# A change to a kernel

A Trainium2 kernel in Tile for eight cores. Each change is traced through the code before it is run; then its result is given, and at the end why.

## The inputs

From the reference program:

~~~python
kernel_name = 'mk_adj_resnorm_d2_adj_r2_18570c'
_drawn_inputs = setup_float32
def setup_float32(seed: int=0):
    np.random.seed(seed)
    _w = jnp.asarray
    def _rec_inputs():
        import jax
        import jax.numpy as jnp
        _gk = jax.random.key(0)
        x = -0.0005207 + 1.001 * jax.random.normal(jax.random.fold_in(_gk, 1), (4096, 128), jnp.float32)
        _a = jax.random.bernoulli(jax.random.fold_in(_gk, 2), 0.00390625, (4096, 4096))
        _a = jnp.logical_or(_a, jnp.swapaxes(_a, -1, -2))
        _a = jnp.logical_or(_a, jnp.eye(4096, dtype=bool))
        _af = _a.astype(jnp.float32)
        _af = _af * jax.random.uniform(jax.random.fold_in(_gk, 3), (4096, 4096), jnp.float32, 0.05, 5.41998)
        adj = _af
        return (x, adj)
    x, adj = _rec_inputs()
    def _L0_gnn_setup():
        import jax, jax.numpy as jnp
        import numpy as np
        N = 4096
        C = 128
        key = jax.random.key(0)
        k1, k2, k3 = jax.random.split(key, 3)
        x = jax.random.normal(k1, (N, C), dtype=jnp.float32)
        evals = jax.random.uniform(k2, (N,), dtype=jnp.float32)
        evecs = jax.random.normal(k3, (N, N), dtype=jnp.float32)
        t = jnp.ones((1,), dtype=jnp.float32)
        return {'x': x, 'evals': evals, 'evecs': evecs, 't': t}
    _L0_gnn_all = _L0_gnn_setup()
    _L0_gnn_in = {k: v for k, v in _L0_gnn_all.items() if k in ('evals', 't')}
    del _L0_gnn_all
    def _L1_gnn_setup():
        import jax, jax.numpy as jnp
        import numpy as np
        key = jax.random.key(0)
        k1, k2, k3, k4 = jax.random.split(key, 4)
        N, H = (4096, 128)
        inputs = jax.random.normal(k1, (N, H), dtype=jnp.float32)
        adj = jax.random.uniform(k2, (N, N), dtype=jnp.float32)
        W = jax.random.normal(k3, (H, H), dtype=jnp.float32)
        b = jax.random.normal(k4, (H,), dtype=jnpp.float32) if False else jax.random.normal(k4, (H,), dtype=jnp.float32)
        return {'inputs': inputs, 'adj': adj, 'W': W, 'b': b}
    _L1_gnn_all = _L1_gnn_setup()
    _L1_gnn_in = {k: v for k, v in _L1_gnn_all.items() if k in ('W', 'b')}
    del _L1_gnn_all
    return {'x': x, 'adj': adj, 'L0_gnn_evals': _L0_gnn_in['evals'], 'L0_gnn_t': _L0_gnn_in['t'], 'L1_gnn_W': _L1_gnn_in['W'], 'L1_gnn_b': _L1_gnn_in['b']}
def setup_float32(seed=0):
    import zlib
    import numpy as np
    out = dict(_drawn_inputs(seed))
    spreads = {}
    factors = {}
    for name, (base, spread) in spreads.items():
        noise = np.random.default_rng([zlib.crc32(name.encode()), seed]).standard_normal(out[name].shape)
        drawn = base * np.exp(spread * noise) if base else spread * noise
        out[name] = jnp.asarray(drawn.astype(out[name].dtype))
    for name, factor in factors.items():
        out[name] = (out[name] * factor).astype(out[name].dtype)
    return out
def setup_inputs():
    return {k: jnp.asarray(v).astype(jnp.bfloat16) for k, v in setup_float32(0).items()}
~~~

## The kernel

This version passes the check below.

~~~python
import concourse.bass as bass
from concourse import mybir
G = [list(range(8))]
BF = mybir.dt.bfloat16
F32 = mybir.dt.float32
F32R = mybir.dt.float32r
ALU = mybir.AluOpType
ACTF = mybir.ActivationFunctionType
ENG = mybir.EngineType
def input_shard_spec():
    return {
        "adj": (None, ("core_a", "core_b", "hbm")),
        "L0_gnn_evals": (("core_a", "core_b", "hbm"),),
    }
def kernel(tc, ins, outs):
    nc = tc.nc
    with (
        tc.sbuf_pool(name="sb", bufs=1) as sb,
        tc.psum_pool(name="pmm", bufs=6) as pmm,
        tc.psum_pool(name="prd", bufs=2) as prd,
    ):
        r1 = [sb.tile([128, 9, 129], BF, name=f"r1_{i}") for i in range(4)]
        r2 = [sb.tile([128, 8, 128], BF, name=f"r2_{i}") for i in range(3)]
        r2 += [sb.tile([128, 8, 64], BF, name=f"r2_{i}") for i in (3, 4)]
        og = [sb.tile([128, 8, 2, 128], BF, name="og_0")]
        og += [sb.tile([64, 8, 2, 128], BF, name=f"og_{i}") for i in (1, 2)]
        outs_all = [t[:, 0:8, :] for t in r1] + [t[:] for t in r2 + og]
        with tc.collective(replica_groups=G, shared_outs=outs_all, sems=15) as cc:
            with tc.manual_schedule(engines={ENG.PE, ENG.SP, ENG.Pool, ENG.DVE, ENG.Activation}):
                body(nc, tc, cc, sb, pmm, prd, r1, r2, og, ins, outs[0])
def body(nc, tc, cc, sb, pmm, prd, r1, r2, og, ins, out):
    x, adj, ev, t_in = ins["x"], ins["adj"], ins["L0_gnn_evals"], ins["L0_gnn_t"]
    W, b = ins["L1_gnn_W"], ins["L1_gnn_b"]
    ones = sb.tile([128, 128], BF, name="ones")
    ident = sb.tile([128, 128], BF, name="ident")
    ident32 = sb.tile([128, 128], F32R, name="ident32")
    nc.vector.memset(ones[:], 1.0)
    x_sb = [sb.tile([128, 512], BF, name=f"x{j}") for j in range(8)]
    A = [sb.tile([128, 4, 512], BF, name=f"A{j}") for j in range(8)]
    def load_x(j, eng):
        eng.dma_start(
            out=x_sb[j][:], in_=x[j * 512 : (j + 1) * 512, :].rearrange("(p i) c -> p (i c)", p=128)
        )
    def load_a(j, i0, i1, eng):
        eng.dma_start(
            out=A[j][:, i0:i1, :],
            in_=adj[j * 512 : (j + 1) * 512, :].rearrange("(p i) k -> p i k", p=128)[:, i0:i1, :],
        )
    load_a(0, 0, 1, nc.sync)
    load_x(0, nc.scalar)
    load_a(0, 1, 2, nc.sync)
    load_a(0, 2, 4, nc.sync)
    load_x(1, nc.scalar)
    load_a(1, 0, 2, nc.sync)
    load_a(1, 2, 4, nc.sync)
    ev_sb = sb.tile([128, 4], BF, name="ev_sb")
    t_sb = sb.tile([128, 1], BF, name="t_sb")
    for j in range(2, 8):
        load_x(j, nc.sync)
        load_a(j, 0, 2, nc.sync)
        if j < 7:
            load_a(j, 2, 4, nc.sync)
        else:
            load_a(j, 2, 3, nc.sync)
            load_a(j, 3, 4, nc.sync)
    nc.gpsimd.affine_select(
        out=ident[:], in_=ones[:], compare_op=ALU.is_equal, fill=0.0, base=0,
        pattern=[[-1, 128]], channel_multiplier=1,
    )
    nc.gpsimd.tensor_copy(ident32[:], ident[:])
    nc.gpsimd.dma_start(out=ev_sb[:], in_=ev[:].rearrange("(p k) -> p k", p=128))
    nc.gpsimd.dma_start(out=t_sb[:], in_=t_in[:].unsqueeze(0).to_broadcast([128, 1]))
    W_sb = sb.tile([128, 128], BF, name="W_sb")
    b_sb = sb.tile([128, 128], BF, name="b_sb")
    xo = sb.tile([128, 4, 128], BF, name="xo")
    pid = nc.sync.partition_id()
    nc.sync.dma_start(
        out=xo[:].rearrange("p i c -> p (i c)"),
        in_=x[bass.ds(pid * 512, 512), :].rearrange("(p i) c -> p (i c)", p=128),
    )
    nc.sync.dma_start(out=W_sb[:], in_=W[:, :])
    nc.sync.dma_start(out=b_sb[:], in_=b[:].unsqueeze(0).to_broadcast([128, 128]))
    nt = sb.tile([128, 1], F32, name="nt")
    coef = sb.tile([128, 4], F32, name="coef")
    mhalf = sb.tile([128, 1], F32, name="mhalf")
    nc.vector.memset(mhalf[:], -0.5)
    for i in range(4):
        nc.vector.memset(r1[i][:, 8, 128:129], 1.0)
    AT = [sb.tile([128, 4, 2, 4, 128, 2], BF, name=f"AT{j}") for j in range(2)]
    y = [sb.tile([128, 129], BF, name=f"y{k}") for k in range(4)]
    for k in range(4):
        nc.vector.memset(y[k][:, 128:129], 1.0)
    warm = pmm.tile([128, 128], F32, name="mm")
    for _ in range(18):
        nc.tensor.matmul(warm[:], lhsT=ones[:], rhs=ones[:], start=True, stop=True)
    xs = [prd.tile([128, 2, 128], F32, name="rd") for _ in range(2)]
    def p1(j, i):
        Av = A[j][:].rearrange("p i (q four) -> p i four q", four=4)
        for kt in (0, 2, 1, 3):
            nc.tensor.matmul(
                xs[kt % 2][:, kt // 2, :], lhsT=Av[:, i, kt, :], rhs=x_sb[j][:, i * 128 : (i + 1) * 128],
                start=(j == 0 and i == 0 and kt < 2), stop=(j == 7 and i == 3), skip_group_check=True,
            )
    def tpose(j, ih, eng):
        Av = A[j][:].bitcast(F32R).rearrange("p i (q h) -> p i h q", h=2)
        tp = pmm.tile([128, 2, 2, 128], F32R, name="mm")
        for i2 in range(2):
            for h in range(2):
                nc.tensor.transpose(tp[:, h, i2, :], Av[:, 2 * ih + i2, h, :], ident32[:])
        dst = AT[j // 4][:, j % 4, :, 2 * ih : 2 * ih + 2, :, :].rearrange("p h i n two -> p h (i n two)")
        src = tp[:].bitcast(BF).rearrange("p h i n -> p h (i n)")
        if eng == 0:
            nc.vector.tensor_copy(dst, src)
        else:
            nc.scalar.copy(dst, src)
    for j in range(8):
        for ih in range(2):
            p1(j, 2 * ih)
            if (j, ih) == (7, 1):
                break
            p1(j, 2 * ih + 1)
            if j < 7:
                tpose(j, ih, ih)
        if j == 3:
            nc.vector.tensor_scalar(out=nt[:], in0=t_sb[:], scalar1=1e-8, scalar2=-1.0, op0=ALU.max, op1=ALU.mult)
            nc.scalar.activation(coef[:], ev_sb[:], ACTF.Exp, scale=nt[:, 0:1])
    p1(7, 3)
    for q in range(2):
        nc.vector.tensor_scalar(
            out=y[2 * q][:, 0:128], in0=xs[0][:, q, :], scalar1=coef[:, 2 * q : 2 * q + 1], scalar2=None, op0=ALU.mult
        )
        nc.scalar.activation(y[2 * q + 1][:, 0:128], xs[1][:, q, :], ACTF.Copy, scale=coef[:, 2 * q + 1 : 2 * q + 2])
    tpose(7, 0, 0)
    tpose(7, 1, 1)
    for i in range(4):
        nc.gpsimd.tensor_copy(r1[i][:, 8, 0:128], xo[:, i, :])
    s1 = [sb.tile([128, 8, 129], BF, name=f"s1_{i}") for i in range(4)]
    def p2(i, js):
        for j0, j1 in js:
            mp = pmm.tile([128, 3, 129], F32, name="mm")
            for j in range(j0, j1):
                for kt in range(4):
                    nc.tensor.matmul(
                        mp[:, j - j0, :], lhsT=AT[j // 4][:, j % 4, kt // 2, i, :, kt % 2], rhs=y[kt][:],
                        start=(kt == 0), stop=(kt == 3),
                    )
            nc.scalar.copy(s1[i][:, j0:j1, :], mp[:, 0 : j1 - j0, :])
    sems = list(cc.sems)
    sem_n = [0]
    def send(dst, src, **kw):
        sem = sems[sem_n[0]]
        sem_n[0] += 1
        inc = cc.remote_dma_broadcast_einops(dst, src, remote_sem=sem, **kw)
        cc.wait_inc(sem, inc, acquire=[dst])
    def send1(i):
        send(r1[i][:, 0:8, :], s1[i][:], rearrange="R p S f -> S p R f")
    x1 = [sb.tile([128, 128], BF, name=f"x1_{i}") for i in range(4)]
    x1T = [sb.tile([128, 128], BF, name=f"x1T_{i}") for i in range(4)]
    rdeg = [sb.tile([128, 1], F32, name=f"rdeg{i}") for i in range(4)]
    ddeg = [sb.tile([128, 128], BF, name=f"ddeg{i}") for i in range(4)]
    def red1_pe(i):
        v = prd.tile([128, 129], F32, name="rd")
        for r in range(9):
            nc.tensor.matmul(v[:], lhsT=ident[:], rhs=r1[i][:, r, :], start=(r == 0), stop=(r == 8))
        return v
    def red1_dve(i):
        v = sb.tile([128, 129], F32, name=f"v{i}")
        nc.vector.tensor_reduce(
            out=v[:], in_=r1[i][:].rearrange("p r c -> p c r"), axis=mybir.AxisListType.X, op=ALU.add
        )
        return v
    mva = [sb.tile([128, 2], F32, name=f"mva{i}") for i in range(4)]
    rsa = [sb.tile([128, 1], F32, name=f"rsa{i}") for i in range(4)]
    dg = [sb.tile([128, 1], F32, name=f"dg{i}") for i in range(4)]
    def lnstats(h, mv, rs, tag):
        st = sb.tile([128, 6], F32, name=f"st{tag}")
        nc.vector.bn_stats(out=st[:], in_=h)
        nc.vector.bn_aggr(out=mv[:], in_=st[:])
        nc.gpsimd.tensor_scalar(out=rs[:], in0=mv[:, 1:2], scalar1=1e-5, scalar2=None, op0=ALU.add)
        nc.gpsimd.tensor_tensor(out=rs[:], in0=rs[:], in1=mhalf[:], op=ALU.pow)
    def ln1_stats(i, v):
        lnstats(v[:, 0:128], mva[i], rsa[i], f"a{i}")
        if i < 2:
            nc.vector.reciprocal(out=rdeg[i][:], in_=v[:, 128:129])
        else:
            nc.vector.tensor_copy(dg[i][:], v[:, 128:129])
    def ln1_apply(i, v):
        nc.vector.tensor_scalar(
            out=x1[i][:], in0=v[:, 0:128], scalar1=mva[i][:, 0:1], scalar2=rsa[i][:, 0:1],
            op0=ALU.subtract, op1=ALU.mult,
        )
        if i < 2:
            nc.scalar.activation(ddeg[i][:], ident[:], ACTF.Copy, scale=v[:, 128:129])
    H = [(0, 3), (3, 6), (6, 8)]
    p2(0, H)
    send1(0)
    p2(1, H)
    send1(1)
    p2(2, H)
    v0 = red1_dve(0)
    ln1_stats(0, v0)
    send1(2)
    v1 = red1_dve(1)
    p2(3, H)
    ln1_apply(0, v0)
    ln1_stats(1, v1)
    send1(3)
    v2 = red1_dve(2)
    ln1_apply(1, v1)
    acc = {}
    s2 = [sb.tile([128, 8, 128], BF, name=f"s2_{i}") for i in range(3)]
    s2 += [sb.tile([128, 8, 64], BF, name=f"s2_{i}") for i in (3, 4)]
    def p3(i, kts):
        if i not in acc:
            acc[i] = [pmm.tile([128, 4, 128], F32, name="mm") for _ in range(2)]
        for h in range(2):
            for kt in kts:
                cols = AT[h][:, :, kt // 2, i, :, kt % 2] if i < 2 else AT[h][:, :, kt // 2, 2:4, 0:64, kt % 2]
                nc.tensor.matmul(acc[i][h][:], lhsT=x1[kt][:], rhs=cols, start=(kt == 0), stop=(kt == 3))
    def fin3(i):
        nc.vector.tensor_copy(s2[i][:, 0:4, :], acc[i][0][:])
        nc.scalar.copy(s2[i][:, 4:8, :], acc[i][1][:])
        send(r2[i][:], s2[i][:], rearrange="R p S f -> S p R f")
    def p3_last(g):
        for h in range(2):
            a = pmm.tile([128, 4, 64], F32, name="mm")
            for kt in range(4):
                nc.tensor.matmul(
                    a[:], lhsT=x1[kt][:], rhs=AT[h][:, :, kt // 2, 2 + g, 64:128, kt % 2],
                    start=(kt == 0), stop=(kt == 3),
                )
            if h == 0:
                nc.vector.tensor_copy(s2[3 + g][:, 0:4, :], a[:])
            else:
                nc.scalar.copy(s2[3 + g][:, 4:8, :], a[:])
        send(r2[3 + g][:], s2[3 + g][:], rearrange="R p S f -> S p R f")
    xr = [x1[0], x1[1]] + [sb.tile([128, 128], BF, name=f"xr_{i}") for i in (2, 3)]
    dn = [sb.tile([128, 1], F32, name=f"dn{i}") for i in range(4)]
    def tr(i):
        tp = prd.tile([128, 128], BF, name="rd")
        nc.tensor.transpose(tp[:], x1[i][:], ident[:])
        if i < 2:
            nc.scalar.copy(x1T[i][:], tp[:])
        else:
            for q in range(2):
                nc.scalar.copy(x1T[2 + q][:, (i - 2) * 64 : (i - 1) * 64], tp[:, q * 64 : (q + 1) * 64])
    def regroup(i):
        for q in range(2):
            src, dst = slice(q * 64, (q + 1) * 64), slice((i - 2) * 64, (i - 1) * 64)
            nc.sync.dma_start(out=xr[2 + q][dst, :], in_=x1[i][src, :])
    def regroup_deg(i):
        for q in range(2):
            src, dst = slice(q * 64, (q + 1) * 64), slice((i - 2) * 64, (i - 1) * 64)
            nc.sync.dma_start(out=dn[2 + q][dst, :], in_=dg[i][src, :])
    def dprep(i):
        nc.vector.reciprocal(out=rdeg[i][:], in_=dn[i][:])
        nc.scalar.activation(ddeg[i][:], ident[:], ACTF.Copy, scale=dn[i][:, 0:1])
    for i in range(3):
        p3(i, [0])
    tr(0)
    ln1_stats(2, v2)
    for i in range(2):
        p3(i, [1])
    v3 = red1_pe(3)
    p3(2, [1])
    tr(1)
    regroup_deg(2)
    ln1_apply(2, v2)
    regroup(2)
    ln1_stats(3, v3)
    regroup_deg(3)
    for i in range(3):
        p3(i, [2])
    ln1_apply(3, v3)
    regroup(3)
    tr(2)
    for i in range(3):
        p3(i, [3])
        fin3(i)
    tr(3)
    dprep(2)
    dprep(3)
    p3_last(0)
    p3_last(1)
    o = [sb.tile([128, 128], BF, name=f"o{i}") for i in range(4)]
    hs = [sb.tile([128, 128], F32, name=f"h{i}") for i in range(4)]
    mvb = [sb.tile([128, 2], F32, name=f"mvb{i}") for i in range(4)]
    rsb = [sb.tile([128, 1], F32, name=f"rsb{i}") for i in range(4)]
    def zmm(i):
        z = pmm.tile([128, 128], F32, name="mm")
        nc.tensor.matmul(z[:], lhsT=x1T[i][:], rhs=W_sb[:], start=True, stop=False, skip_group_check=True)
        nc.tensor.matmul(z[:], lhsT=ddeg[i][:], rhs=b_sb[:], start=False, stop=False, skip_group_check=True)
        if i < 3:
            for r in range(8):
                nc.tensor.matmul(
                    z[:], lhsT=r2[i][:, r, :], rhs=W_sb[:], start=False, stop=(r == 7), skip_group_check=True
                )
        else:
            for g in range(2):
                for r in range(8):
                    nc.tensor.matmul(
                        z[g * 64 : (g + 1) * 64, :], lhsT=r2[3 + g][:, r, :], rhs=W_sb[:],
                        start=False, stop=(r == 7), skip_group_check=True,
                    )
        nc.scalar.activation(hs[i][:], z[:], ACTF.Tanh, scale=rdeg[i][:, 0:1])
    def stats(i):
        nc.vector.tensor_tensor(out=hs[i][:], in0=hs[i][:], in1=xr[i][:], op=ALU.add)
        lnstats(hs[i][:], mvb[i], rsb[i], f"b{i}")
    def apply(i):
        nc.vector.tensor_scalar(
            out=o[i][:], in0=hs[i][:], scalar1=mvb[i][:, 0:1], scalar2=rsb[i][:, 0:1], op0=ALU.subtract, op1=ALU.mult
        )
        if i < 2:
            send(og[0][:, :, i, :], o[i][:], repeat="R p f -> S p R f")
            if i == 1:
                nc.sync.dma_start(
                    out=out[:, :].rearrange("(r p h i) c -> h p r i c", r=8, p=128, h=2)[0], in_=og[0][:]
                )
        else:
            for i2 in range(2):
                send(og[i - 1][:, :, i2, :], o[i][i2 * 64 : (i2 + 1) * 64, :], repeat="R p f -> S p R f")
            nc.sync.dma_start(
                out=out[:, :].rearrange("(r q n h i) c -> q h n r i c", r=8, q=2, n=64, h=2)[i - 2, 1],
                in_=og[i - 1][:],
            )
    zmm(0)
    zmm(1)
    stats(0)
    zmm(2)
    stats(1)
    apply(0)
    zmm(3)
    stats(2)
    apply(1)
    stats(3)
    apply(2)
    apply(3)
~~~

## The check

Each version is built for the chip and then run in the instruction-level simulator with its race detector on. The run must end, and the outputs must be finite and agree with the reference within bounds. A version can fail by a data race, a semaphore race, a deadlock, NaN or inf, wrong values, a read of memory that it has not written, or a refusal by the build. The simulator fills memory that was never written with NaN and refuses most reads of bytes that still belong to an earlier tile. Tile gives a tile its slot at its first write; tiles of one tag take their slots in the order in which the code first writes them, while other ready work may be reordered; a deadlock over slots is found when the kernel is built.

## Change 1, to the kernel above

~~~diff
--- before.py
+++ after.py
@@ -20,12 +20,10 @@
         tc.psum_pool(name="prd", bufs=2) as prd,
     ):
         r1 = [sb.tile([128, 9, 129], BF, name=f"r1_{i}") for i in range(4)]
-        r2 = [sb.tile([128, 8, 128], BF, name=f"r2_{i}") for i in range(3)]
-        r2 += [sb.tile([128, 8, 64], BF, name=f"r2_{i}") for i in (3, 4)]
-        og = [sb.tile([128, 8, 2, 128], BF, name="og_0")]
-        og += [sb.tile([64, 8, 2, 128], BF, name=f"og_{i}") for i in (1, 2)]
+        r2 = [sb.tile([128, 8, 2, 64], BF, name=f"r2_{i}") for i in range(4)]
+        og = [sb.tile([64, 8, 2, 128], BF, name=f"og_{i}") for i in range(4)]
         outs_all = [t[:, 0:8, :] for t in r1] + [t[:] for t in r2 + og]
-        with tc.collective(replica_groups=G, shared_outs=outs_all, sems=15) as cc:
+        with tc.collective(replica_groups=G, shared_outs=outs_all, sems=17) as cc:
             with tc.manual_schedule(engines={ENG.PE, ENG.SP, ENG.Pool, ENG.DVE, ENG.Activation}):
                 body(nc, tc, cc, sb, pmm, prd, r1, r2, og, ins, outs[0])
 def body(nc, tc, cc, sb, pmm, prd, r1, r2, og, ins, out):
@@ -154,7 +152,11 @@
         cc.wait_inc(sem, inc, acquire=[dst])
     def send1(i):
         send(r1[i][:, 0:8, :], s1[i][:], rearrange="R p S f -> S p R f")
-    x1 = [sb.tile([128, 128], BF, name=f"x1_{i}") for i in range(4)]
+    x1d = [sb.tile([128, 130], BF, name=f"x1_{i}") for i in range(4)]
+    xd = [sb.tile([128, 130], BF, name=f"xd_{i}") for i in range(4)]
+    x1 = [t[:, 0:128] for t in x1d]
+    xr = [t[:, 0:128] for t in xd]
+    dn = [t[:, 128:130].bitcast(F32) for t in xd]
     x1T = [sb.tile([128, 128], BF, name=f"x1T_{i}") for i in range(4)]
     rdeg = [sb.tile([128, 1], F32, name=f"rdeg{i}") for i in range(4)]
     ddeg = [sb.tile([128, 128], BF, name=f"ddeg{i}") for i in range(4)]
@@ -171,7 +173,6 @@
         return v
     mva = [sb.tile([128, 2], F32, name=f"mva{i}") for i in range(4)]
     rsa = [sb.tile([128, 1], F32, name=f"rsa{i}") for i in range(4)]
-    dg = [sb.tile([128, 1], F32, name=f"dg{i}") for i in range(4)]
     def lnstats(h, mv, rs, tag):
         st = sb.tile([128, 6], F32, name=f"st{tag}")
         nc.vector.bn_stats(out=st[:], in_=h)
@@ -180,17 +181,15 @@
         nc.gpsimd.tensor_tensor(out=rs[:], in0=rs[:], in1=mhalf[:], op=ALU.pow)
     def ln1_stats(i, v):
         lnstats(v[:, 0:128], mva[i], rsa[i], f"a{i}")
-        if i < 2:
-            nc.vector.reciprocal(out=rdeg[i][:], in_=v[:, 128:129])
-        else:
-            nc.vector.tensor_copy(dg[i][:], v[:, 128:129])
+        nc.vector.tensor_copy(x1d[i][:, 128:130].bitcast(F32), v[:, 128:129])
     def ln1_apply(i, v):
         nc.vector.tensor_scalar(
-            out=x1[i][:], in0=v[:, 0:128], scalar1=mva[i][:, 0:1], scalar2=rsa[i][:, 0:1],
+            out=x1[i], in0=v[:, 0:128], scalar1=mva[i][:, 0:1], scalar2=rsa[i][:, 0:1],
             op0=ALU.subtract, op1=ALU.mult,
         )
-        if i < 2:
-            nc.scalar.activation(ddeg[i][:], ident[:], ACTF.Copy, scale=v[:, 128:129])
+        for nh in range(2):
+            src, dst = slice(nh * 64, (nh + 1) * 64), slice(i % 2 * 64, (i % 2 + 1) * 64)
+            nc.sync.dma_start(out=xd[i // 2 * 2 + nh][dst, :], in_=x1d[i][src, :])
     H = [(0, 3), (3, 6), (6, 8)]
     p2(0, H)
     send1(0)
@@ -208,53 +207,43 @@
     v2 = red1_dve(2)
     ln1_apply(1, v1)
     acc = {}
-    s2 = [sb.tile([128, 8, 128], BF, name=f"s2_{i}") for i in range(3)]
-    s2 += [sb.tile([128, 8, 64], BF, name=f"s2_{i}") for i in (3, 4)]
+    s2 = [sb.tile([128, 8, 2, 64], BF, name=f"s2_{i}") for i in range(4)]
     def p3(i, kts):
         if i not in acc:
-            acc[i] = [pmm.tile([128, 4, 128], F32, name="mm") for _ in range(2)]
+            acc[i] = [pmm.tile([128, 4, 2, 64], F32, name="mm") for _ in range(2)]
         for h in range(2):
             for kt in kts:
-                cols = AT[h][:, :, kt // 2, i, :, kt % 2] if i < 2 else AT[h][:, :, kt // 2, 2:4, 0:64, kt % 2]
-                nc.tensor.matmul(acc[i][h][:], lhsT=x1[kt][:], rhs=cols, start=(kt == 0), stop=(kt == 3))
+                ih, nh = i // 2, i % 2
+                nc.tensor.matmul(
+                    acc[i][h][:], lhsT=x1[kt],
+                    rhs=AT[h][:, :, kt // 2, 2 * ih : 2 * ih + 2, 64 * nh : 64 * nh + 64, kt % 2],
+                    start=(kt == 0), stop=(kt == 3),
+                )
     def fin3(i):
-        nc.vector.tensor_copy(s2[i][:, 0:4, :], acc[i][0][:])
-        nc.scalar.copy(s2[i][:, 4:8, :], acc[i][1][:])
-        send(r2[i][:], s2[i][:], rearrange="R p S f -> S p R f")
+        nc.vector.tensor_copy(s2[i][:, 0:4, :, :], acc[i][0][:])
+        nc.scalar.copy(s2[i][:, 4:8, :, :], acc[i][1][:])
+        send(r2[i][:], s2[i][:], rearrange="R p S i f -> S p R i f")
     def p3_last(g):
         for h in range(2):
             a = pmm.tile([128, 4, 64], F32, name="mm")
             for kt in range(4):
                 nc.tensor.matmul(
-                    a[:], lhsT=x1[kt][:], rhs=AT[h][:, :, kt // 2, 2 + g, 64:128, kt % 2],
+                    a[:], lhsT=x1[kt], rhs=AT[h][:, :, kt // 2, 2 + g, 64:128, kt % 2],
                     start=(kt == 0), stop=(kt == 3),
                 )
-            if h == 0:
-                nc.vector.tensor_copy(s2[3 + g][:, 0:4, :], a[:])
+            if h == 0 and g == 0:
+                nc.vector.tensor_copy(s2[3][:, 0:4, g, :], a[:])
             else:
-                nc.scalar.copy(s2[3 + g][:, 4:8, :], a[:])
-        send(r2[3 + g][:], s2[3 + g][:], rearrange="R p S f -> S p R f")
-    xr = [x1[0], x1[1]] + [sb.tile([128, 128], BF, name=f"xr_{i}") for i in (2, 3)]
-    dn = [sb.tile([128, 1], F32, name=f"dn{i}") for i in range(4)]
+                nc.scalar.copy(s2[3][:, 4 * h : 4 * h + 4, g, :], a[:])
+        send(r2[3][:, :, g, :], s2[3][:, :, g, :], rearrange="R p S f -> S p R f")
     def tr(i):
         tp = prd.tile([128, 128], BF, name="rd")
-        nc.tensor.transpose(tp[:], x1[i][:], ident[:])
-        if i < 2:
-            nc.scalar.copy(x1T[i][:], tp[:])
-        else:
-            for q in range(2):
-                nc.scalar.copy(x1T[2 + q][:, (i - 2) * 64 : (i - 1) * 64], tp[:, q * 64 : (q + 1) * 64])
-    def regroup(i):
-        for q in range(2):
-            src, dst = slice(q * 64, (q + 1) * 64), slice((i - 2) * 64, (i - 1) * 64)
-            nc.sync.dma_start(out=xr[2 + q][dst, :], in_=x1[i][src, :])
-    def regroup_deg(i):
-        for q in range(2):
-            src, dst = slice(q * 64, (q + 1) * 64), slice((i - 2) * 64, (i - 1) * 64)
-            nc.sync.dma_start(out=dn[2 + q][dst, :], in_=dg[i][src, :])
+        nc.tensor.transpose(tp[:], x1[i], ident[:])
+        for nh in range(2):
+            nc.scalar.copy(x1T[i // 2 * 2 + nh][:, i % 2 * 64 : (i % 2 + 1) * 64], tp[:, nh * 64 : (nh + 1) * 64])
     def dprep(i):
-        nc.vector.reciprocal(out=rdeg[i][:], in_=dn[i][:])
-        nc.scalar.activation(ddeg[i][:], ident[:], ACTF.Copy, scale=dn[i][:, 0:1])
+        nc.vector.reciprocal(out=rdeg[i][:], in_=dn[i])
+        nc.scalar.activation(ddeg[i][:], ident[:], ACTF.Copy, scale=dn[i])
     for i in range(3):
         p3(i, [0])
     tr(0)
@@ -264,74 +253,64 @@
     v3 = red1_pe(3)
     p3(2, [1])
     tr(1)
-    regroup_deg(2)
     ln1_apply(2, v2)
-    regroup(2)
     ln1_stats(3, v3)
-    regroup_deg(3)
     for i in range(3):
         p3(i, [2])
+    dprep(0)
     ln1_apply(3, v3)
-    regroup(3)
     tr(2)
     for i in range(3):
         p3(i, [3])
+        if i == 0:
+            dprep(1)
         fin3(i)
     tr(3)
-    dprep(2)
-    dprep(3)
     p3_last(0)
-    p3_last(1)
     o = [sb.tile([128, 128], BF, name=f"o{i}") for i in range(4)]
     hs = [sb.tile([128, 128], F32, name=f"h{i}") for i in range(4)]
     mvb = [sb.tile([128, 2], F32, name=f"mvb{i}") for i in range(4)]
     rsb = [sb.tile([128, 1], F32, name=f"rsb{i}") for i in range(4)]
     def zmm(i):
         z = pmm.tile([128, 128], F32, name="mm")
-        nc.tensor.matmul(z[:], lhsT=x1T[i][:], rhs=W_sb[:], start=True, stop=False, skip_group_check=True)
-        nc.tensor.matmul(z[:], lhsT=ddeg[i][:], rhs=b_sb[:], start=False, stop=False, skip_group_check=True)
-        if i < 3:
-            for r in range(8):
-                nc.tensor.matmul(
-                    z[:], lhsT=r2[i][:, r, :], rhs=W_sb[:], start=False, stop=(r == 7), skip_group_check=True
-                )
-        else:
-            for g in range(2):
-                for r in range(8):
-                    nc.tensor.matmul(
-                        z[g * 64 : (g + 1) * 64, :], lhsT=r2[3 + g][:, r, :], rhs=W_sb[:],
-                        start=False, stop=(r == 7), skip_group_check=True,
-                    )
+        nc.tensor.matmul(z[:], lhsT=x1T[i][:], rhs=W_sb[:], start=True, stop=False)
+        nc.tensor.matmul(z[:], lhsT=ddeg[i][:], rhs=b_sb[:], start=False, stop=False)
+        for r in range(8):
+            nc.tensor.matmul(
+                z[:], lhsT=r2[i][:, r, :, :].rearrange("p i f -> p (i f)"), rhs=W_sb[:], start=False, stop=(r == 7)
+            )
         nc.scalar.activation(hs[i][:], z[:], ACTF.Tanh, scale=rdeg[i][:, 0:1])
+    def add(i):
+        nc.vector.tensor_tensor(out=hs[i][:], in0=hs[i][:], in1=xr[i], op=ALU.add)
     def stats(i):
-        nc.vector.tensor_tensor(out=hs[i][:], in0=hs[i][:], in1=xr[i][:], op=ALU.add)
         lnstats(hs[i][:], mvb[i], rsb[i], f"b{i}")
+    rows = out[:, :].rearrange("(r nh n ih i2) c -> ih nh n r i2 c", r=8, nh=2, n=64, ih=2)
     def apply(i):
         nc.vector.tensor_scalar(
             out=o[i][:], in0=hs[i][:], scalar1=mvb[i][:, 0:1], scalar2=rsb[i][:, 0:1], op0=ALU.subtract, op1=ALU.mult
         )
-        if i < 2:
-            send(og[0][:, :, i, :], o[i][:], repeat="R p f -> S p R f")
-            if i == 1:
-                nc.sync.dma_start(
-                    out=out[:, :].rearrange("(r p h i) c -> h p r i c", r=8, p=128, h=2)[0], in_=og[0][:]
-                )
-        else:
-            for i2 in range(2):
-                send(og[i - 1][:, :, i2, :], o[i][i2 * 64 : (i2 + 1) * 64, :], repeat="R p f -> S p R f")
-            nc.sync.dma_start(
-                out=out[:, :].rearrange("(r q n h i) c -> q h n r i c", r=8, q=2, n=64, h=2)[i - 2, 1],
-                in_=og[i - 1][:],
-            )
+        for i2 in range(2):
+            send(og[i][:, :, i2, :], o[i][i2 * 64 : (i2 + 1) * 64, :], repeat="R p f -> S p R f")
     zmm(0)
+    p3_last(1)
+    add(0)
+    stats(0)
+    dprep(2)
     zmm(1)
-    stats(0)
+    dprep(3)
+    apply(0)
     zmm(2)
+    add(1)
     stats(1)
-    apply(0)
     zmm(3)
+    add(2)
     stats(2)
+    add(3)
     apply(1)
     stats(3)
     apply(2)
     apply(3)
+    for arm in tc.SwitchCoreId([ENG.SP], n=256):
+        if arm.logical % 8 == 0:
+            for i in range(4):
+                nc.sync.dma_start(out=rows[i // 2, i % 2], in_=og[i][:])
~~~

### Trace

1. Hunks in order.
 - `r2` becomes four `[128, 8, 2, 64]` tiles, `og` four `[64, 8, 2, 128]` tiles, and `sems` goes from 15 to 17.
 - `x1`, `xr` and `dn` become views of new 130-column tiles `x1d` and `xd`. `dg` goes.
 - `ln1_stats` writes the degree into `x1d[i][:, 128:130]` for every i. `ln1_apply` adds two SP DMAs into `xd`.
 - `s2`, `p3`, `fin3` and `p3_last` regroup rows. `tr` splits every block. `regroup` and `regroup_deg` go. `dprep` serves all four i.
 - `dprep`, `p3_last(1)` and `add` are reordered. `zmm` is uniform. `apply` sends two halves for each i.
 - The stores move to the end, into `tc.SwitchCoreId`, for arms with `arm.logical % 8 == 0`.

2. Does the semaphore list run out? `send1` takes 0 to 3, `fin3` for i = 0..2 takes 4 to 6, and `p3_last` for g = 0, 1 takes 7 and 8. `apply` takes two for each of four i, which is 9 to 16. That makes 17, each index used once, so no two transfers share a count.

3. Are the degree bytes aligned and written? A row of `x1d` is 260 bytes, and column 128 starts at byte 256, a multiple of 4. The bitcast view is `[128, 1]` fp32 with a row step of 65 words. The writer is `nc.vector.tensor_copy(x1d[i][:, 128:130].bitcast(F32), v[:, 128:129])`, and `ln1_apply(i)` writes columns 0:128. Each `ln1_stats(i)` precedes its `ln1_apply(i)`, whose DMAs read all 130 columns. The source rows are fully written.

4. Is every row of `xd` written before it is read? The destination is `xd[i // 2 * 2 + nh][dst, :]`.
 - i=0: rows 0:64 of xd0 and xd1. i=1: rows 64:128 of xd0 and xd1.
 - i=2: rows 0:64 of xd2 and xd3. i=3: rows 64:128 of xd2 and xd3.
 
 All four tiles are filled. `dprep(0)` comes after `ln1_apply(1)`, and `dprep(1)` later still. `dprep(2)` and `dprep(3)` come after `ln1_apply(3)`. `add(i)` reads `xr[i]` later. These are ordinary tile accesses, so Tile orders the DMA against its reader. A DMA between partition ranges through dim 0 is legal.

5. Do the rows agree across uses? `AT[..., i, n, two]` stands for row 4n+i of block j.
 - `p3(0)`: ih=0, nh=0. `p3(1)`: ih=0, nh=1. `p3(2)`: ih=1, nh=0.
 - `p3_last(g)` takes `2 + g, 64:128`, which is ih=1, nh=1, the missing quarter.
 
 The order inside a group is (i2, f), so `zmm` places partition i2*64+f. `xd` places x1[2ih+i2] rows nh*64+f at i2*64+f. `tr` writes `x1T[i // 2 * 2 + nh]` at columns `i % 2 * 64` onward, the same order. The store uses `(r nh n ih i2)`: row = 512r + 256nh + 4n + 2ih + i2. With n = f this is 4(64nh+f)+2ih+i2, which matches. The three terms of `z` and the residual refer to the same rows.

6. Shapes in `p3`: the rhs is `[128, 4, 2, 64]`, 512 moving columns, and `acc` is 512 fp32, one 2 KiB bank. `fin3` copies halves of S: 0:4 from h=0, 4:8 from h=1. In `p3_last`, `4 * h : 4 * h + 4` for (g=1, h=0) is 0:4 on ACT, and (g=0, h=0) is 0:4 on DVE. For h=1 it is 4:8. All of `s2[3]` is written: g=0 before its send, g=1 before its own. The second write touches other bytes than the first send reads.

7. Does `zmm` still accumulate properly without `skip_group_check`? Every matmul now writes all of `z[:]`, with `start=True` once and `stop` at r=7. There is one group in its bank, so no zero region of another group is cleared. The lhsT merges (i f), contiguous, into 128 columns.

8. Can PSUM slots deadlock? For tag "mm", six `acc` tiles fill the pool. Then come two `a` of `p3_last(0)`, `z0`, two `a` of `p3_last(1)`, and z1 to z3. The first `a` needs `acc[0]` released by `fin3(0)`. On DVE `fin3(0)` stands behind `dprep(1)`, which needs the xd1 DMAs of `ln1_apply(0)` and `(1)`. Those depend only on r1[0] and r1[1], so the chain ends. For tag "rd": xs0, xs1, tp0, v3, tp1, tp2, tp3. If `tr(2)` gets v3's slot it needs `ln1_apply(3)`, which waits on Pool's `rsa[3]` and on `dprep(0)` ahead of it on DVE. Neither waits for `tr(2)`.

9. Can cores wait on each other in a ring? `zmm(0)` now precedes `p3_last(1)` on PE, and it needs r2[0] from all cores. Every core's `fin3(0)` comes earlier in its own program and waits for no `zmm`. Thus `zmm(0)` proceeds, then `p3_last(1)` sends. `zmm(3)` needs only those. The added SP DMAs of `ln1_apply(0)` stand before `send1(3)`. They need r1[0] only, plus DVE's `red1_dve(1)` ahead of the apply, hence sends 0 and 1, both issued earlier everywhere. For `ln1_apply(1)`, `red1_dve(2)` needs send 2, also earlier. No cycle, whichever queue issues the sends.

10. PSUM collisions: `fin3` lets DVE and ACT read different tiles, so different banks. `tr` copies twice on ACT alone. `v3` is read by DVE alone. `p3_last` uses one reader per tile. Two live tiles never share a bank.

11. Operand legality: `dn[i]` is an SBUF `[128, 1]` fp32 pointer for ACT's scale and an input for DVE's reciprocal. `add` has two SBUF inputs, both starting at partition 0. No GpSimd operand is in PSUM. The SBUF total stays far below the limit: A and AT take 64 KiB, and r1, r2, og, s1 and s2 about 50 KiB.

12. Does the last store read landed data? Each `send` issues `cc.wait_inc(sem, inc, acquire=[dst])` for its slice of `og[i]`, both slices for each i, before the switch. The DMA then reads `og[i][:]`, so both acquires cover it. The four stores cover (ih, nh) = (0,0), (0,1), (1,0), (1,1), which is the whole output, all r included.

13. Is the output of the other seven cores missed? Each core formerly wrote all of `out`, and now only the core with logical % 8 == 0 does. If `out` is one buffer or the check reads the leader's copy, the result is complete. If every core's own copy is compared, seven hold NaN. The printed lines do not show which, and the Trainium skill does not say. How the switch carries the pending waits is also not printed.

14. Weighing: indices, row order, semaphores, slots and cross-core order all close. The riskiest new access is the degree read by `dprep` through `dn`, closed by `nc.sync.dma_start(out=xd[i // 2 * 2 + nh][dst, :], in_=x1d[i][src, :])`, which fills both halves first. The remaining doubt is the leader-only store, which would show as unwritten output. The forecast is a pass.

Verdict before the run: it passes the check (chance of passing: 72 in 100).

### Result

The version passed the check.

## Why change 1 passed

A near version read memory that it had not written, or went out of bounds:

~~~text
concourse.bass_interp.WorkerFailure: Worker process crashed during simulation: 2 (exit code 1), 3 (exit code 1), 4 (exit code 1), 6 (exit code 1), 7 (exit code 1), 8 (exit code 1)
Worker 2 raised RuntimeError: Attempt to read data for sbuf tensor og_0_112 (id: 15) accessed memory that's uninitialized
(The other workers' errors are in this exception's `raised`, and on stderr.)
~~~

From that version to this one (the hunks that bear on the fault; 8 others are left out):

~~~diff
--- before.py
+++ after.py
@@ -24,10 +21,8 @@
     ):
         r1 = [sb.tile([128, 9, 129], BF, name=f"r1_{i}") for i in range(4)]
-        r2 = [sb.tile([128, 8, 128], BF, name=f"r2_{i}") for i in range(3)]
-        r2 += [sb.tile([128, 8, 64], BF, name=f"r2_{i}") for i in (3, 4)]
-        og = [sb.tile([128, 8, 2, 128], BF, name="og_0")]
-        og += [sb.tile([64, 8, 2, 128], BF, name=f"og_{i}") for i in (1, 2)]
+        r2 = [sb.tile([128, 8, 2, 64], BF, name=f"r2_{i}") for i in range(4)]
+        og = [sb.tile([64, 8, 2, 128], BF, name=f"og_{i}") for i in range(4)]
         outs_all = [t[:, 0:8, :] for t in r1] + [t[:] for t in r2 + og]
-        with tc.collective(replica_groups=G, shared_outs=outs_all, sems=15) as cc:
+        with tc.collective(replica_groups=G, shared_outs=outs_all, sems=17) as cc:
             with tc.manual_schedule(engines={ENG.PE, ENG.SP, ENG.Pool, ENG.DVE, ENG.Activation}):
                 body(nc, tc, cc, sb, pmm, prd, r1, r2, og, ins, outs[0])
@@ -292,68 +274,43 @@
     def zmm(i):
         z = pmm.tile([128, 128], F32, name="mm")
-        nc.tensor.matmul(z[:], lhsT=x1T[i][:], rhs=W_sb[:], start=True, stop=False, skip_group_check=True)
-        nc.tensor.matmul(z[:], lhsT=ddeg[i][:], rhs=b_sb[:], start=False, stop=False, skip_group_check=True)
-        if i < 3:
-            for r in range(8):
-                nc.tensor.matmul(
-                    z[:], lhsT=r2[i][:, r, :], rhs=W_sb[:], start=False, stop=(r == 7), skip_group_check=True
-                )
-        else:
-            for g in range(2):
-                for r in range(8):
-                    nc.tensor.matmul(
-                        z[g * 64 : (g + 1) * 64, :], lhsT=r2[3 + g][:, r, :], rhs=W_sb[:],
-                        start=False, stop=(r == 7), skip_group_check=True,
-                    )
+        nc.tensor.matmul(z[:], lhsT=x1T[i][:], rhs=W_sb[:], start=True, stop=False)
+        nc.tensor.matmul(z[:], lhsT=ddeg[i][:], rhs=b_sb[:], start=False, stop=False)
+        for r in range(8):
+            nc.tensor.matmul(
+                z[:], lhsT=r2[i][:, r, :, :].rearrange("p i f -> p (i f)"), rhs=W_sb[:], start=False, stop=(r == 7)
+            )
         nc.scalar.activation(hs[i][:], z[:], ACTF.Tanh, scale=rdeg[i][:, 0:1])
+    def add(i):
+        nc.vector.tensor_tensor(out=hs[i][:], in0=hs[i][:], in1=xr[i], op=ALU.add)
     def stats(i):
-        nc.vector.tensor_tensor(out=hs[i][:], in0=hs[i][:], in1=xr[i][:], op=ALU.add)
         lnstats(hs[i][:], mvb[i], rsb[i], f"b{i}")
-    def gather(dst, pieces):
-        sem = sems[sem_n[0]]
-        sem_n[0] += 1
-        for arm in tc.SwitchCoreId([ENG.Pool], n=256):
-            node = arm.node_id_4
-            rank = arm.logical % CHIP
-            phys = [
-                logical_to_physical_core_id(arm.logical - rank + r, node, trn_type="TRN2") for r in range(CHIP)
-            ]
-            root = PhysicalAddress.from_phys(phys[0], node_id=node)
-            masks = [get_dma_mask_from_physical(p, phys[0]) for p in phys]
-            for at, src in pieces:
-                cc.remote_dma(
-                    at(rank), src, remote_sem=sem, pid=root.pnc, routing_id=root.rid, dma_engine_mask=masks[rank]
-                )
-            if rank == 0:
-                cc.wait_inc(sem, len(pieces) * sum(m.bit_count() for m in masks), acquire=[dst[:]])
+    rows = out[:, :].rearrange("(r nh n ih i2) c -> ih nh n r i2 c", r=8, nh=2, n=64, ih=2)
     def apply(i):
         nc.vector.tensor_scalar(
             out=o[i][:], in0=hs[i][:], scalar1=mvb[i][:, 0:1], scalar2=rsb[i][:, 0:1], op0=ALU.subtract, op1=ALU.mult
         )
-        if i < 2:
-            gather(og[0], [(lambda r: og[0][:, r, i, :], o[i][:])])
-            if i == 1:
-                nc.sync.dma_start(
-                    out=out[:, :].rearrange("(r p h i) c -> h p r i c", r=8, p=128, h=2)[0], in_=og[0][:]
-                )
-        else:
-            gather(
-                og[i - 1],
-                [(lambda r, i2=i2: og[i - 1][:, r, i2, :], o[i][i2 * 64 : (i2 + 1) * 64, :]) for i2 in range(2)],
-            )
-            nc.sync.dma_start(
-                out=out[:, :].rearrange("(r q n h i) c -> q h n r i c", r=8, q=2, n=64, h=2)[i - 2, 1],
-                in_=og[i - 1][:],
-            )
+        for i2 in range(2):
+            send(og[i][:, :, i2, :], o[i][i2 * 64 : (i2 + 1) * 64, :], repeat="R p f -> S p R f")
     zmm(0)
+    p3_last(1)
+    add(0)
+    stats(0)
+    dprep(2)
     zmm(1)
-    stats(0)
+    dprep(3)
+    apply(0)
     zmm(2)
+    add(1)
     stats(1)
-    apply(0)
     zmm(3)
+    add(2)
     stats(2)
+    add(3)
     apply(1)
     stats(3)
     apply(2)
     apply(3)
+    for arm in tc.SwitchCoreId([ENG.SP], n=256):
+        if arm.logical % 8 == 0:
+            for i in range(4):
+                nc.sync.dma_start(out=rows[i // 2, i % 2], in_=og[i][:])
~~~

The place where it could most easily have broken is the output gather: a core that stores `og` must first have received all of it. In the passing version `send(og[i][:, :, i2, :], ..., repeat="R p f -> S p R f")` pushes each core's rows to every core. The read inside the arm waits, because `cc.wait_inc(sem, inc, acquire=[dst])` holds this core's later reads of `og` until the count is met; it executes nothing itself. `if arm.logical % 8 == 0` then leaves the store to one core.

The near version's `gather` aims every transfer at `phys[0]`, and only `rank == 0` announces a count. Its stores of `og[0]`, `og[1]` and `og[2]` stand outside any rank test, so all cores read tiles that only the root receives. On the others nothing writes `og_0`, and padding the join's wait writes no data. That is the message: worker 2 read `og_0_112`, "uninitialized". That worker 2 is a non-root core is likely; the map is not printed.

The rule, that unwritten memory may as a rule not be read, comes from the message; who receives comes from the code. The push alone would have filled `og` everywhere. No run of a root-only gather with the guarded store is shown.

On a chip. No chip run of this version is shown, and a pass in the simulator leaves that open.

The trace in hindsight. The forecast was right. Step 12 decided it: both slices of each `og[i]` are acquired before the store reads the tile.

Step 9 is false in "`zmm(3)` needs only those": it reads both halves of `r2[3]`, so also the send of `p3_last(0)`, and `x1T[3]` and `ddeg[3]`. The send of `p3_last(0)` comes earlier on every core, so no ring arises.

Step 8's "Those depend only on r1[0] and r1[1]" holds for the data alone. On DVE `v2 = red1_dve(2)` stands ahead of `ln1_apply(1, v1)`, so `r1[2]` must have landed too, as step 9 says; send 2 is issued earlier on every core, so the chain still ends.

Recounted and right: 4 + 3 + 2 + 8 = 17 semaphores; a 260-byte row; 512 moving columns; 64 KiB, and 50,312 bytes for "about 50 KiB".

Step 13 rested on unprinted lines. The pass settles that a store by the leader alone satisfies the check. How the switch carries waits is answered by the acquire rule: a read in an arm waits for the announced count.

To carry over. When an output gather or its store is restricted to one core, check that every core that executes the store is also a receiver of the whole buffer: the destination of the transfers and the rank test on the store must agree.
